# A change to a kernel

A Trainium2 kernel in raw Bass. Each change is traced through the code before it is run; then its result is given, and at the end why.

## The inputs

The reference program's inputs, by name, type and shape:

~~~text
x: float32 [16, 128, 128]
ctx_1024: float32 [16, 128, 128]
fside_Bx16xSxS2_0: float32 [16, 16, 128, 128]
L0_xattn_Wq: float32 [128, 128]
L0_xattn_bq: float32 [128]
L0_xattn_Wk: float32 [128, 128]
L0_xattn_bk: float32 [128]
L0_xattn_Wv: float32 [128, 128]
L0_xattn_bv: float32 [128]
L0_xattn_Wo: float32 [128, 128]
L0_xattn_bo: float32 [128]
L0_ffn_ln1_g: float32 [128]
L0_ffn_ln1_b: float32 [128]
L0_ffn_ln2_g: float32 [128]
L0_ffn_ln2_b: float32 [128]
L0_ffn_wq: float32 [128, 128]
L0_ffn_bq: float32 [128]
L0_ffn_wk: float32 [128, 128]
L0_ffn_bk: float32 [128]
L0_ffn_wv: float32 [128, 128]
L0_ffn_bv: float32 [128]
L0_ffn_wo: float32 [128, 128]
L0_ffn_bo: float32 [128]
L0_ffn_gate_w: float32 [128, 8]
L0_ffn_gate_b: float32 [8]
L0_ffn_w1: float32 [8, 128, 512]
L0_ffn_b1: float32 [8, 512]
L0_ffn_w2: float32 [8, 512, 128]
L0_ffn_b2: float32 [8, 128]
~~~

## The kernel

This version passes the check below. Parts that the changes do not touch are left out, as marked.

~~~python
import numpy as np
from contextlib import ExitStack
import concourse.bass as bass
from concourse import mybir
B, S, D = 16, 128, 128
NH, HD = 16, 8
E, F = 8, 512
FC = F // 128
EPS = 1e-5
SCALE = HD ** -0.5
G = 4
NG = NH // G
PAIR = 2 * S
NPAIR = B // 2
UNROLL = 4
NT = 3
ROWS = NT * NT * HD
KROWS = 96
VC = 32
# ... lines 20 to 25 stand in the diff
    if not isinstance(value, int) or value > 0:
        eng.wait_ge(sem, value)
        if apart is not None and not isinstance(value, int):
            eng.sem_inc(apart, 1)
class Step:
    def __init__(self, eng, layer, t):
        fixed = isinstance(t, int)
        snap = (lambda v: v) if fixed else eng.snap
        self.layer, self.t = layer, t
# ... lines 35 to 39 left out
    def group(self, k, g):
        return self.groups + (B * NG * self.layer + k * NG + g)
    def maxuse(self, k, g):
        return self.maxes + (B * PERM_M * (self.layer - 1) + k * PERM_M + g)
    def pair(self, j):
        return self.t * 2 + (NPAIR * self.layer + j)
# ... lines 46 to 52 stand in the diff
        def sb(name, shape, dt=f32):
            return ctx.enter_context(nc.sbuf_tensor(name, shape, dt))
        def sem(name):
            return ctx.enter_context(nc.semaphore(name))
        x_sb = sb("x_sb", [128, B, D])
        y_sb = sb("y_sb", [128, B, D])
        xn = sb("xn", [128, 2, 2, D])
# ... lines 60 to 63 left out
        ctx_in = sb("ctx_in", [128, 2, 2, D])
        hT = sb("hT", [128, 2, 2, PAIR])
        qk = sb("qk", [128, 2, PAIR])
        rest = sb("rest", [128, 2, PAIR])
        parts = sb("parts", [128, 2, NT, 2, PAIR], bf16)
# ... lines 69 to 74 stand in the diff
        maxT = sb("maxT", [128, 2, 128], bf16)
        outT = sb("outT", [128, 2, NG * S])
        rowsum_inv = sb("rowsum_inv", [128, NH])
        att = sb("att", [128, D])
        attT = sb("attT", [128, S])
# ... lines 80 to 89 left out
        cols = sb("cols", [128, 8])
        xbq_scaled = sb("xbq_scaled", [128, 1])
        rows = sb("rows", [128, 4, D])
        gate_w = sb("gate_w", [128, E])
# ... lines 94 to 102 stand in the diff
        is_best = sb("is_best", [128, B, E])
        expert_no = sb("expert_no", [128, E])
# ... lines 105 to 111 stand in the diff
        mbk = [ctx.enter_context(nc.psum_tensor(f"max_bank{i}", [128, G * S], f32)) for i in range(2)]
# ... lines 113 to 118 stand in the diff
        s_x = sem("x_loaded")
        s_w = sem("weights_loaded")
        s_moe = sem("expert_weights_loaded")
# ... lines 122 to 125 left out
        s_out = sem("out_stored")
        s_pool_const = sem("pool_constants")
# ... lines 128 to 133 left out
        s_xn = sem("xn_ready")
        s_t = sem("transposed")
        s_hT = sem("hT_ready")
        s_qkp = sem("qk_products")
        s_qk = sem("qk_ready")
        s_hi = sem("high_parts")
        s_r1 = sem("first_rest")
        s_mid = sem("middle_parts")
        s_lo = sem("low_parts")
        s_resbias = sem("residual_biased")
        s_vp = sem("v_products")
# ... lines 145 to 148 left out
        s_mparts = sem("max_parts")
        s_e = sem("scores_ready")
# ... lines 151 to 157 left out
        s_atr = sem("attention_transposed")
        s_attT = sem("attT_ready")
        s_oproj = sem("out_projected")
# ... lines 161 to 174 stand in the diff
                st = Step(eng, layer, t)
                for k in range(UNROLL):
                    slot(st, k, last)
# ... lines 178 to 183 stand in the diff
            sp.dma_start(x_sb[:, 0:4, :], xr[:, 0:4, :]).then_inc(s_x, 16)
            sp.dma_start(x_sb[:, 4:B, :], xr[:, 4:B, :]).then_inc(s_x, 16)
            for k in wx:
                sp.dma_start(wx[k][:], a["w_" + k]).then_inc(s_w, 16)
            sp.dma_start(wxo[:].rearrange("p d n -> p (d n)"),
                         bass.AP(tensor=a["w_xo"].tensor, offset=a["w_xo"].offset,
                                 ap=[[0, TQ], [HD * D, TR], [1, HD * D]])).then_inc(s_w, 16)
            sp.dma_start(cols[:], a["cols"]).then_inc(s_w, 16)
# ... lines 192 to 222 left out
            def load_ctx(first, i, pair_no):
                wait(sp, s_t, pair_no - 1)
                sp.dma_start(ctx_in[:, i, :, :],
                             a["ctx"][bass.ds(first, 2)].rearrange("b s d -> s b d")).then_inc(s_ctx[i], 16)
            sp.wait_ge(s_dve_const, 1)
            for layer in (SELF, CROSS, FFN):
                z = Step(sp, layer, 0)
                if layer == CROSS:
                    for n in range(3):
                        load_bias(n, z.batch(n), n, 0)
                    for j in range(2):
                        load_ctx(2 * j, j, z.pair(j))
# ... lines 235 to 242 stand in the diff
                def slot(st, k, last):
                    j = k // 2
                    if layer == CROSS and not (last and k >= 1):
                        load_bias(st.first + (k + 3), st.batch(k + 3), (k + 3) % 4, 0)
                    if k % 2 == 0:
                        if not (last and j == 1):
                            read_stack(layer, st.turn(j + 1), (j + 1) % 2, st.pair(j + 1))
                        if not last:
                            if layer == CROSS:
# ... lines 252 to 262 stand in the diff
            nc.gpsimd.memset(minus_half[:], -0.5).then_inc(s_pool_const, 1)
            nc.gpsimd.memset(causal[:], 0.0).then_inc(s_pool_const, 1)
            nc.gpsimd.memset(pick[:], 0.0).then_inc(s_pool_const, 1)
            nc.gpsimd.memset(in_block[:], 1.0).then_inc(s_pool_const, 1)
            pool.wait_ge(s_pool_const, 5)
            nc.gpsimd.affine_select(out=ident[:], in_=ident[:], compare_op=ALU.not_equal, fill=1.0, base=0,
                                    pattern=[[-1, 128]], channel_multiplier=1).then_inc(s_pool_const, 1)
            nc.gpsimd.affine_select(out=causal[:], in_=causal[:], compare_op=ALU.is_ge, fill=MASKED, base=0,
                                    pattern=[[1, S]], channel_multiplier=-1).then_inc(s_pool_const, 1)
            nc.gpsimd.affine_select(out=pick[:], in_=pick[:], compare_op=ALU.not_equal, fill=1.0, base=0,
                                    pattern=[[-1, NH], [0, S]], channel_multiplier=1).then_inc(s_pool_const, 1)
            nc.gpsimd.affine_select(out=in_block[:], in_=in_block[:], compare_op=ALU.is_ge, fill=0.0, base=0,
                                    pattern=[[-TR, TQ]], channel_multiplier=1).then_inc(s_pool_const, 1)
            pool.wait_ge(s_pool_const, 9)
            nc.gpsimd.affine_select(out=in_block[:], in_=in_block[:], compare_op=ALU.is_ge, fill=0.0, base=TR - 1,
                                    pattern=[[TR, TQ]], channel_multiplier=-1).then_inc(s_pool_const, 1)
            nc.gpsimd.affine_select(out=pick[:], in_=pick[:], compare_op=ALU.not_equal, fill=1.0, base=-NH,
# ... lines 280 to 285 stand in the diff
                nc.gpsimd.tensor_scalar(vareps[:], meanvar[:, :, 1], EPS, None, ALU.add).then_inc(s_ve, 1)
                wait(pool, s_ve, norm_no + 1)
                nc.gpsimd.tensor_tensor(rstd[:], vareps[:], minus_half[:], ALU.pow).then_inc(s_rstd, 1)
            def norm_no(st, j):
                return st.pair(j) if st.layer < FFN else (st.t * 4 + (2 * NPAIR + 2 * j))
            def start_pair(st, j):
# ... lines 292 to 294 left out
                if st.layer != SELF:
# ... lines 296 to 298 left out
                    for s in range(2):
                        r = res[:, st.first + (2 * j + s), :]
                        last = nc.gpsimd.tensor_tensor(r, r, row, ALU.add)
# ... lines 302 to 315 left out
            for layer in (SELF, CROSS, FFN):
# ... lines 317 to 323 left out
                def slot(st, k, last):
# ... lines 325 to 327 left out
                    if k % 2 == 1:
                        if layer == SELF and not (last and j == 1):
                            self_values(st, j + 1)
# ... lines 331 to 341 stand in the diff
                return nc.tensor.matmul(o, lhsT, rhs, start=start, stop=stop, **kw)
            def tr(o, src, stop=True):
                return nc.tensor.matmul(o, src, ident[:], start=True, stop=stop, is_transpose=True)
            def transposes(st, j):
                i = j % 2
                wait(pe, s_xn, st.pair(j) * 2 + 2)
                if st.layer == SELF:
                    wait(pe, s_r1, st.pair(j))
# ... lines 350 to 357 left out
            def qk_products(st, j):
                i, key_side = j % 2, 1 if st.layer == CROSS else 0
                wq, wk = ("xq", "xk") if st.layer == CROSS else ("fq", "fk")
                wait(pe, s_hT, st.pair(j) + 1 - NPAIR)
                mm(pb[:, 0:PAIR], wx[wq][:], hT[:, i, 0, :])
                mm(pb[:, PAIR:2 * PAIR], wx[wk][:], hT[:, i, key_side, :]).then_inc(s_qkp, 1)
            def v_products(st, j):
                i, key_side = j % 2, 1 if st.layer == CROSS else 0
                wv = wx["xv" if st.layer == CROSS else "fv"]
                for s in range(2):
                    last = mm(pb[:, s * S:(s + 1) * S], hT[:, i, key_side, s * S:(s + 1) * S], wv[:])
                last.then_inc(s_vp, 1)
            def score_maxes(st, k, g):
                wait(pe, s_mfree, st.maxuse(k, g) + (1 - 2 + MFREE_CREDIT))
                if g == 0:
                    wait(pe, s_stack[k // 2 % 2], st.turn(k // 2) * READS + READS)
                i, s, bank = k // 2 % 2, k % 2, mbk[(k * PERM_M + g) % 2]
                for h in range(G):
                    last = mm(bank[:, h * S:(h + 1) * S],
                              stack[:, i, 0, g * G + h, s * S:(s + 1) * S], stack[:, i, 1, g * G + h, s * S:(s + 1) * S])
                last.then_inc(s_mp, 1)
            def max_transposed(st, k):
                wait(pe, s_mparts, st.batch(k) + (1 - B))
                wait(pe, s_mfree, st.maxuse(k, NG) + (1 - 2 + MFREE_CREDIT))
                bank = mbk[(k * PERM_M + NG) % 2]
                nc.tensor.transpose(bank[:].bitcast(bf16)[:, 0:128], maxparts[:], identb[:]).then_inc(s_mp, 1)
# ... lines 384 to 419 left out
            def attention_transposed(st, k):
                wait(pe, s_att, st.batch(k) + 1)
                tr(fb[:, 0:S], att[:]).then_inc(s_atr, 1)
            def out_projected(st, k):
# ... lines 424 to 429 left out
                else:
                    wait(pe, s_attT, st.batch(k) + (1 - 2 * B))
# ... lines 432 to 438 stand in the diff
            for layer in (SELF, CROSS, FFN):
                z = Step(pe, layer, 0)
                full = layer != SELF
                for j in range(2):
                    if layer == CROSS and j == 0:
                        pe.wait_ge(s_r1, NPAIR)
                    if layer == FFN and j == 0:
                        pe.wait_ge(s_v, 2 * B)
# ... lines 447 to 449 left out
                    if full:
                        qk_products(z, j)
                        wait(pe, s_qk, z.pair(j) + 1 - NPAIR)
                    if full and j == 0:
                        v_products(z, 0)
                if full:
# ... lines 456 to 530 stand in the diff
                i = j % 2
                wait(act, s_t, st.pair(j) + 1)
                wait(act, s_vp, st.pair(j) - NPAIR - 1)
                if st.layer == CROSS:
                    nc.scalar.copy(hT[:, i, :, :].rearrange("p a k -> p (a k)"), pb[:]).then_inc(s_hT, 1)
                else:
                    nc.scalar.activation(hT[:, i, 0, :], pb[:, 0:PAIR], ACT.Identity,
                                         bias=cols[:, 5:6], scale=cols[:, 4:5]).then_inc(s_hT, 1)
# ... lines 539 to 558 left out
            def middle_parts(st, j):
                i, n = j % 2, 1 if st.layer == SELF else 2
                wait(act, s_r1, st.pair(j) + 1)
                nc.scalar.copy(parts[:, i, 1, 0:n, :], rest[:, 0:n, :]).then_inc(s_mid, 1)
            def exponentials(st, k, g):
                wait(act, s_e, st.group(k, g) + 1)
                wait(act, s_pv, st.group(k, g) + (1 - 4 + PV_CREDIT))
                nc.scalar.activation(probs[:, g, :], sbk[g % 2][:], ACT.Exp,
                                     scale=1.0 if st.layer == CROSS else SCALE).then_inc(s_p, 1)
            def take_out(st, k):
                wait(act, s_pv, st.group(k, NG) + PV_CREDIT)
                wait(act, s_otr, st.batch(k) + (1 - 2 + OTR_CREDIT))
                nc.scalar.copy(outT[:, k % 2, :], obk[k % 2][:]).then_inc(s_oevac, 1)
            def take_attT(st, k):
                wait(act, s_atr, st.batch(k) + (1 - 2 * B))
# ... lines 574 to 579 stand in the diff
                full = layer != SELF
                for j in range(2):
                    if full:
                        take_hT(z, j)
# ... lines 584 to 628 stand in the diff
            nc.vector.memset(vaug[:], 0.0).then_inc(s_chain, 1)
# ... lines 630 to 643 stand in the diff
            def row_stats(src, no):
                wait(dve, s_rstd, no, s_apart_dve)
                for s in range(2):
                    last = nc.vector.bn_stats(stats[:, s, :], src(s))
                last.then_inc(s_stats, 1)
                wait(dve, s_stats, no + 1, s_apart_dve)
                for s in range(2):
                    nc.vector.bn_aggr(meanvar[:, s, :], stats[:, s, :]).then_inc(s_mv, 1)
            def normalise(dst, src, no, sem_done):
                wait(dve, s_mv, no * 2 + 2)
                wait(dve, s_rstd, no + 1)
                for s in range(2):
                    nc.vector.tensor_scalar(dst(s), src(s), meanvar[:, s, 0:1], rstd[:, s:s + 1],
                                            ALU.subtract, ALU.mult).then_inc(sem_done, 1)
# ... lines 658 to 661 left out
            def xn_rows(j):
                return lambda s: xn[:, j % 2, s, :]
# ... lines 664 to 687 left out
            def take_values(st, j):
                wait(dve, s_vp, st.pair(j) + 1 - NPAIR)
                wait(dve, s_pv, (st.pair(j) * 2 - 2) * NG + PV_CREDIT)
                row = rows[:, 0 if st.layer == CROSS else 2, :]
                for s in range(2):
                    nc.vector.tensor_tensor(vaug[:, (2 * j + s) % UNROLL, :, 0:HD],
                                            pb[:, s * S:(s + 1) * S].rearrange("p (h d) -> p h d", d=HD),
                                            row.rearrange("p (h d) -> p h d", d=HD), ALU.add).then_inc(s_v, 1)
# ... lines 696 to 710 left out
            def max_parts(st, k):
                wait(dve, s_mfree, st.maxuse(k, NG) + MFREE_CREDIT)
                nc.vector.tensor_scalar(maxparts[:, 0:NH], rowmax[:], -1.0, None, ALU.mult).then_inc(s_mhi, 1)
                wait(dve, s_mhi, st.batch(k) + (1 - B))
                nc.vector.scalar_tensor_tensor(out=maxparts[:, NH:2 * NH], in0=rowmax[:], scalar=-1.0,
                                               in1=maxparts[:, 0:NH], op0=ALU.mult,
                                               op1=ALU.subtract).then_inc(s_mparts, 1)
# ... lines 718 to 750 left out
            for layer in (SELF, CROSS, FFN):
# ... lines 752 to 755 left out
                for j in range(2):
# ... lines 757 to 760 left out
                    if full and j == 0:
                        take_values(z, 0)
                if full:
                    for g in range(NG):
# ... lines 765 to 834 stand in the diff
    g = {k: np.ascontiguousarray(v) for k, v in inputs.items()}
    x_ = lambda n: g["L0_xattn_" + n]
    f_ = lambda n: g["L0_ffn_" + n]
    arrays = {
        "x": g["x"], "ctx": g["ctx_1024"], "bias": g["fside_Bx16xSxS2_0"],
        "w_xq": x_("Wq").T, "w_xk": x_("Wk").T, "w_xv": x_("Wv").T, "w_xo": x_("Wo").T,
        "w_fq": f_("wq"), "w_fk": f_("wk"), "w_fv": f_("wv"), "w_fo": f_("wo"),
        "cols": np.stack([x_("bq"), x_("bk"), f_("bq"), f_("bk"), f_("ln1_g"), f_("ln1_b"),
# ... lines 843 to 849 stand in the diff
    aps = {k: nc.dram_tensor("in_" + k, v.shape, mybir.dt.from_np(v.dtype), kind="ExternalInput").ap()
           for k, v in arrays.items()}
    out = nc.dram_tensor("out", (B, S, D), mybir.dt.float32, kind="ExternalOutput").ap()
# ... lines 853 to 855 left out
~~~

## The check

Each version is built for the chip and then run in the instruction-level simulator with its race detector on. The run must end, and the outputs must be finite and agree with the reference within bounds. A version can fail by a data race, a semaphore race, a deadlock, NaN or inf, wrong values, a read of memory that it has not written, or a refusal by the build. The simulator fills memory that was never written with NaN and refuses most reads of bytes that still belong to an earlier tile.

## Change 1, to the kernel above

~~~diff
--- before.py
+++ after.py
@@ -20,6 +20,10 @@
 MASKED = -1e30
 TR = D // HD
 TQ = S // TR
+TILE = 128
+NTILES = B * S // TILE + E - 1
+TBUF = 4
+WIDTH = 2 * D + 1
 SELF, CROSS, FFN = 0, 1, 2
 PERM_M = NG + 1
 def wait(eng, sem, value, apart=None):
@@ -46,7 +50,7 @@
     def turn(self, j):
         return self.t + (NPAIR // 2 * self.layer + j // 2)
 def build(nc, a, out):
-    f32, bf16 = mybir.dt.float32, mybir.dt.bfloat16
+    f32, bf16, i32 = mybir.dt.float32, mybir.dt.bfloat16, mybir.dt.int32
     ALU, ACT, AX = mybir.AluOpType, mybir.ActivationFunctionType, mybir.AxisListType
     ctx = ExitStack()
     with ctx:
@@ -69,6 +73,7 @@
         stack = sb("stack", [KROWS, 2, 2, NH, PAIR], bf16)
         vaug = sb("vaug", [128, UNROLL, NH, VC])
         bias_in = sb("bias_in", [128, 4, NH, S])
+        rows_out = bias_in[:].rearrange("p a h k -> p (a h k)")[:, 0:B * WIDTH].rearrange("p (b w) -> p b w", w=WIDTH)
         probs = sb("probs", [128, NG, G * S])
         rowmax = sb("rowmax", [128, NH])
         maxparts = sb("maxparts", [128, 128], bf16)
@@ -94,9 +99,8 @@
         gate_b = sb("gate_b", [128, E])
         w1 = sb("w1", [128, E, F])
         w2 = sb("w2", [128, E, FC, D])
-        b1 = sb("b1", [128, E, FC])
-        b2 = sb("b2", [1, E, D])
-        ones_row = sb("ones_row", [1, S])
+        b1_rows = sb("b1_rows", [128, E, F])
+        b2_rows = sb("b2_rows", [128, E, D])
         hn2T = sb("hn2T", [128, B * S])
         logits = sb("logits", [128, B, E])
         best = sb("best", [128, B])
@@ -105,7 +109,23 @@
         place = sb("place", [128, B, E])
         first_best = sb("first_best", [128, B])
         onehot = sb("onehot", [128, B, E])
-        mid = sb("mid", [128, 2, FC, S])
+        before = sb("before", [128, 128])
+        ones = sb("ones", [128, 128])
+        prefix = sb("prefix", [128, 2, B // 2 + B, E])
+        tile_ends = sb("tile_ends", [128, B])
+        over_end = sb("over_end", [128, E, B])
+        starts = sb("starts", [128, 2, E // 2 + E])
+        place_in = sb("place_in", [128, B, E])
+        position = sb("position", [128, B])
+        position_i = sb("position_i", [128, B], i32)
+        tile_no = sb("tile_no", [128, NTILES])
+        started = sb("started", [1, NTILES, E])
+        tile_expert = sb("tile_expert", [1, NTILES])
+        tile_expert_i = sb("tile_expert_i", [1, NTILES], i32)
+        filler = sb("filler", [128, WIDTH])
+        tile_in = vaug[:].rearrange("p b h c -> p (b h c)")[:, 0:TBUF * WIDTH].rearrange("p (b w) -> p b w", w=WIDTH)
+        hn2T_tile, moe = xn[:, 0, :, :], xn[:, 1, :, :]
+        mid, midT = probs[:, 0:2, :], probs[:, 2:4, :]
         pb = ctx.enter_context(nc.psum_tensor("prep_bank", [128, 512], f32))
         fb = ctx.enter_context(nc.psum_tensor("finish_bank", [128, 512], f32))
         sbk = [ctx.enter_context(nc.psum_tensor(f"score_bank{i}", [128, G * S], f32)) for i in range(2)]
@@ -113,6 +133,7 @@
         obk = [ctx.enter_context(nc.psum_tensor(f"out_bank{i}", [128, NG * S], f32)) for i in range(2)]
         scratch = nc.dram_tensor("parts_scratch", (2, 2, NT, HD, NH, PAIR), bf16, kind="Internal").ap()
         row_elems = NH * PAIR
+        routed = nc.dram_tensor("routed_rows", (NTILES * TILE, WIDTH), f32, kind="Internal").ap()
         WRITES, READS = 2 * NT * 16, (NT + 1) * 16
         s_apart_dve = sem("waited_apart_dve")
         s_apart_pool = sem("waited_apart_pool")
@@ -161,14 +182,27 @@
         s_res = sem("residual_done")
         s_g = sem("gate_products")
         s_hn2 = sem("hn2T_ready")
-        s_rr = sem("residuals_summed")
+        s_copied = sem("rows_copied")
+        s_rr = sem("rows_summed")
         s_chain = sem("gate_chain")
+        s_onehot = sem("choices_ready")
+        s_rank = sem("rank_products")
+        s_route = sem("positions_ready")
+        s_fill = sem("filler_written")
+        s_routed = sem("rows_routed")
+        s_tile = [sem(f"tile_loaded{i}") for i in range(TBUF)]
+        s_stored = [sem(f"tile_stored{i}") for i in range(TBUF)]
+        s_xT = sem("tile_transposed")
+        s_tT = sem("hn2T_tile_ready")
         s_up = sem("hidden_products")
-        s_mid2 = sem("hidden_ready")
+        s_mid2 = sem("hidden_biased")
+        s_midp = sem("hidden_transposed")
+        s_midT = sem("midT_ready")
         s_dn = sem("expert_output")
-        s_acc = sem("expert_added")
+        s_moe_out = sem("moe_ready")
+        s_sum = sem("tile_summed")
         P_CREDIT, PV_CREDIT, OEV_CREDIT, OTR_CREDIT, RES_CREDIT, MFREE_CREDIT = 2, 4, 2, 2, 1, 2
-        DN_CREDIT, ACC_CREDIT = 2, 2
+        SUM_CREDIT, COPY_CREDIT = 1, 1
         block = ctx.enter_context(nc.Block())
         def steps(eng, layer, slot):
             def body(t, last):
@@ -178,6 +212,15 @@
             with eng.Fori(0, B // UNROLL - 1) as t:
                 body(t, False)
             body(B // UNROLL - 1, True)
+        def tile_slots(eng, slot):
+            slot(0, 0)
+            with eng.Fori(0, (NTILES - 3) // TBUF) as t:
+                for k in range(1, TBUF + 1):
+                    slot(eng.snap(t * TBUF + k), k)
+            for s in range(NTILES - 2, NTILES + 1):
+                slot(s, s)
+        def due(s, k, ahead):
+            return 0 <= s + ahead < NTILES if isinstance(s, int) else True
         @block.sync
         def _(sp):
             xr = a["x"].rearrange("b s d -> s b d")
@@ -235,8 +278,11 @@
                 if layer == SELF:
                     sp.dma_start(w1[:], a["w1"].rearrange("e h f -> h e f")).then_inc(s_moe, 16)
                     sp.dma_start(w2[:], a["w2"].rearrange("e (c p) h -> p e c h", p=128)).then_inc(s_moe, 16)
-                    sp.dma_start(b1[:], a["b1"]).then_inc(s_moe, 16)
-                    sp.dma_start(b2[:], a["b2"]).then_inc(s_moe, 16)
+                    sp.dma_start(b1_rows[:], a["b1"].partition_broadcast(128)).then_inc(s_moe, 16)
+                    sp.dma_start(b2_rows[:], a["b2"].partition_broadcast(128)).then_inc(s_moe, 16)
+                    sp.wait_ge(s_pool_const, 18)
+                    sp.dma_start(routed.rearrange("(t p) w -> p t w", p=TILE),
+                                 filler[:].unsqueeze(1).to_broadcast([128, NTILES, WIDTH])).then_inc(s_fill, 16)
                 write_parts(layer, z.turn(0), 0, z.pair(0))
                 read_stack(layer, z.turn(0), 0, z.pair(0))
                 write_parts(layer, z.turn(1), 1, z.pair(1))
@@ -252,11 +298,17 @@
                                 load_ctx(st.first + 2 * (j + 2), j, st.pair(j + 2))
                             write_parts(layer, st.turn(j + 2), j, st.pair(j + 2))
                 steps(sp, layer, slot)
-            outr = out.rearrange("b s d -> s b d")
-            with sp.Fori(0, B // 2) as t:
-                sp.wait_ge(s_acc, t * (2 * E) + (2 * E + ACC_CREDIT))
-                sp.dma_start(outr[:, bass.ds(t * 2, 2), :], x_sb[:, bass.ds(t * 2, 2), :]).then_inc(s_out, 16)
-            sp.wait_ge(s_out, 16 * (B // 2))
+            sp.wait_ge(s_routed, 16 * B)
+            def load_tile(i, buf):
+                wait(sp, s_stored[buf], (i - buf) * (16 // TBUF))
+                sp.dma_start(tile_in[:, buf, :], routed[bass.ds(i * TILE, TILE), :]).then_inc(s_tile[buf], 16)
+            for i in range(TBUF - 1):
+                load_tile(i, i)
+            with sp.Fori(0, (NTILES - TBUF + 1) // TBUF) as t:
+                for k in range(TBUF):
+                    load_tile(sp.snap(t * TBUF + (TBUF - 1 + k)), (TBUF - 1 + k) % TBUF)
+            for i in range(TBUF):
+                sp.wait_ge(s_stored[i], 16 * ((NTILES - 1 - i) // TBUF + 1))
         @block.gpsimd
         def _(pool):
             nc.gpsimd.memset(ident[:], 0.0).then_inc(s_pool_const, 1)
@@ -280,6 +332,17 @@
                                     pattern=[[-1, NH], [0, S]], channel_multiplier=1).then_inc(s_pool_const, 1)
             nc.gpsimd.iota(expert_no[:], pattern=[[1, E]], base=0, channel_multiplier=0,
                            allow_small_or_imprecise_dtypes=True).then_inc(s_pool_const, 1)
+            nc.gpsimd.memset(before[:], 1.0).then_inc(s_pool_const, 1)
+            nc.gpsimd.memset(filler[:], 0.0).then_inc(s_pool_const, 1)
+            nc.gpsimd.iota(tile_ends[:], pattern=[[TILE, B]], base=0, channel_multiplier=0,
+                           allow_small_or_imprecise_dtypes=True).then_inc(s_pool_const, 1)
+            nc.gpsimd.iota(tile_no[:], pattern=[[1, NTILES]], base=0, channel_multiplier=0,
+                           allow_small_or_imprecise_dtypes=True).then_inc(s_pool_const, 1)
+            pool.wait_ge(s_pool_const, 16)
+            nc.gpsimd.affine_select(out=before[:], in_=before[:], compare_op=ALU.is_gt, fill=0.0, base=0,
+                                    pattern=[[1, 128]], channel_multiplier=-1).then_inc(s_pool_const, 1)
+            nc.gpsimd.iota(filler[:].bitcast(i32)[:, 2 * D:WIDTH], pattern=[[0, 1]], base=B * S,
+                           channel_multiplier=1).then_inc(s_pool_const, 1)
             pool.wait_ge(s_w, 16 * 15)
             def inverse_deviation(norm_no):
                 wait(pool, s_mv, norm_no * 2 + 2, s_apart_pool)
@@ -331,11 +394,33 @@
                         if not last:
                             low_parts(st, j + 2)
                 steps(pool, layer, slot)
+            pool.wait_ge(s_e, 2 * B * NG)
+            nc.gpsimd.iota(rows_out.bitcast(i32)[:, :, 2 * D], pattern=[[S, B]], base=0,
+                           channel_multiplier=1).then_inc(s_rr, 1)
             with pool.Fori(0, NPAIR) as t:
                 inverse_deviation(t + 4 * NPAIR)
-                pool.wait_ge(s_hn2, t + 1)
-                last = nc.gpsimd.tensor_tensor(x_sb[:, bass.ds(t * 2, 2), :], x_sb[:, bass.ds(t * 2, 2), :],
-                                               y_sb[:, bass.ds(t * 2, 2), :], ALU.add).then_inc(s_rr, 1)
+                nc.gpsimd.tensor_tensor(rows_out[:, bass.ds(t * 2, 2), D:2 * D], x_sb[:, bass.ds(t * 2, 2), :],
+                                        y_sb[:, bass.ds(t * 2, 2), :], ALU.add).then_inc(s_rr, 1)
+            pool.wait_ge(s_fill, 16)
+            pool.wait_ge(s_rr, NPAIR + 1)
+            pool.wait_ge(s_copied, NPAIR + COPY_CREDIT)
+            pool.wait_ge(s_route, 1)
+            for n in range(B):
+                nc.gpsimd.indirect_dma_start(
+                    out=routed, out_offset=bass.IndirectOffsetOnAxis(ap=position_i[:, n:n + 1], axis=0),
+                    in_=rows_out[:, n, :], in_offset=None).then_inc(s_routed, 16)
+            def store_tile(i, buf):
+                wait(pool, s_sum, i + (1 + SUM_CREDIT), s_apart_pool)
+                nc.gpsimd.indirect_dma_start(
+                    out=out.rearrange("b s d -> (b s) d"),
+                    out_offset=bass.IndirectOffsetOnAxis(ap=tile_in[:, buf, :].bitcast(i32)[:, 2 * D:WIDTH], axis=0),
+                    in_=tile_in[:, buf, D:2 * D], in_offset=None,
+                    bounds_check=B * S - 1, oob_is_err=False).then_inc(s_stored[buf], 16)
+            with pool.Fori(0, NTILES // TBUF) as t:
+                for k in range(TBUF):
+                    store_tile(t * TBUF + k, k)
+            for i in range(NTILES // TBUF * TBUF, NTILES):
+                store_tile(i, i % TBUF)
         @block.tensor
         def _(pe):
             def mm(o, lhsT, rhs, start=True, stop=True, **kw):
@@ -432,7 +517,6 @@
                     mm(fb[:, 0:D], attT[:], wx["fo"][:]).then_inc(s_oproj, 1)
             pe.sem_inc(s_pv, PV_CREDIT)
             pe.sem_inc(s_otr, OTR_CREDIT)
-            pe.sem_inc(s_dn, DN_CREDIT)
             pe.wait_ge(s_pool_const, 12)
             pe.wait_ge(s_dve_const, 4)
             pe.wait_ge(s_w, 16 * 15)
@@ -456,75 +540,101 @@
                     for g in range(NG):
                         score_maxes(z, 0, g)
                     max_transposed(z, 0)
-                for g in range(NG // 2):
-                    scores(z, 0, g)
-                    if full:
-                        score_maxes(z, 1, g)
                 def slot(st, k, last):
                     j = k // 2
-                    more = not (last and k >= UNROLL - 1)
-                    more2 = not (last and k >= UNROLL - 2)
+                    more = not (last and k == UNROLL - 1)
                     next_pair = k % 2 == 1 and not (last and j == 1)
                     pair_after = k % 2 == 0 and not last
-                    for g in range(NG // 2, NG):
-                        add_outputs(st, k, g - 2)
-                        scores(st, k, g)
-                        if full and more:
-                            score_maxes(st, k + 1, g)
+                    scores(st, k, 0)
+                    if full and more:
+                        score_maxes(st, k + 1, 0)
+                    scores(st, k, 1)
+                    if full and more:
+                        score_maxes(st, k + 1, 1)
+                    add_outputs(st, k, 0)
+                    scores(st, k, 2)
+                    if full and more:
+                        score_maxes(st, k + 1, 2)
+                    add_outputs(st, k, 1)
+                    if full and next_pair:
+                        wait(pe, s_qk, st.pair(j + (1 if last else 2)) + (1 - NPAIR))
+                        v_products(st, j + 1)
+                    scores(st, k, 3)
+                    if full and more:
+                        score_maxes(st, k + 1, 3)
                     add_outputs(st, k, 2)
                     if pair_after:
                         if full:
                             wait(pe, s_v, st.batch(2 * (j + 1)))
                         transposes(st, j + 2)
-                    if more:
-                        if full:
-                            max_transposed(st, k + 1)
-                        scores(st, k + 1, 0)
                     add_outputs(st, k, 3)
-                    if full and more2:
-                        score_maxes(st, k + 2, 0)
-                    if more:
-                        scores(st, k + 1, 1)
+                    if full and more:
+                        max_transposed(st, k + 1)
                     out_transposed(st, k)
-                    if full and more2:
-                        score_maxes(st, k + 2, 1)
-                    if full and pair_after:
-                        qk_products(st, j + 2)
-                    if full and next_pair:
-                        wait(pe, s_qk, st.pair(j + (1 if last else 2)) + (1 - NPAIR))
-                        v_products(st, j + 1)
-                    if layer == FFN:
-                        attention_transposed(st, k)
                     if full:
+                        if layer == FFN:
+                            attention_transposed(st, k)
+                        if pair_after:
+                            qk_products(st, j + 2)
                         out_projected(st, k)
                 steps(pe, layer, slot)
             pe.wait_ge(s_v, 3 * B)
             pe.wait_ge(s_res, 3 * B + RES_CREDIT)
-            with pe.Fori(0, NPAIR) as t:
-                pe.wait_ge(s_xn, t * 2 + (3 * B + 2))
-                for s in range(2):
-                    last = tr(pb[:, s * S:(s + 1) * S], xn[:, 0, s, :])
-                last.then_inc(s_t, 1)
-                pe.wait_ge(s_hn2, t + 1)
+            with pe.Fori(0, NPAIR // 2) as t:
+                for i in range(2):
+                    pe.wait_ge(s_xn, t * 4 + (3 * B + 2 + 2 * i))
+                    pe.wait_ge(s_hn2, t * 2 + i)
+                    for s in range(2):
+                        last = tr(pb[:, s * S:(s + 1) * S], xn[:, i, s, :])
+                    last.then_inc(s_t, 1)
+            pe.wait_ge(s_hn2, NPAIR)
             for n in range(B):
                 last = mm(fb[:, n * E:(n + 1) * E], hn2T[:, n * S:(n + 1) * S], gate_w[:])
             last.then_inc(s_g, 1)
+            pe.wait_ge(s_onehot, 1)
+            mm(fb[:, 0:B * E], before[:], onehot[:].rearrange("p b e -> p (b e)"))
+            mm(fb[:, B * E:2 * B * E], ones[:], onehot[:].rearrange("p b e -> p (b e)")).then_inc(s_rank, 1)
+            def expert(i):
+                return pe.value_load(tile_expert_i[0:1, i:i + 1] if isinstance(i, int)
+                                     else tile_expert_i[0:1, bass.ds(i, 1)], min_val=0, max_val=E - 1)
+            def tile_transposed(i, k):
+                wait(pe, s_tile[k % TBUF], (i - k % TBUF) * (16 // TBUF) + 16)
+                wait(pe, s_tT, i - 1)
+                tr((pb, fb)[k % 2][:, 0:S], tile_in[:, k % TBUF, 0:D]).then_inc(s_xT, 1)
+            def hidden(i, k):
+                e = expert(i)
+                wait(pe, s_tT, i + 1)
+                wait(pe, s_mid2, i - 1)
+                mm(sbk[k % 2][:], hn2T_tile[:, k % 2, :], w1[:, bass.ds(e, 1), :].rearrange("p o f -> p (o f)")).then_inc(s_up, 1)
+            def hidden_transposed(i, k):
+                wait(pe, s_mid2, i + 1)
+                wait(pe, s_midT, i - 1)
+                for c in range(FC):
+                    last = tr(mbk[k % 2][:, c * S:(c + 1) * S], mid[:, k % 2, c * 128:(c + 1) * 128])
+                last.then_inc(s_midp, 1)
+            def expert_output(i, k):
+                e = expert(i)
+                wait(pe, s_midT, i + 1)
+                wait(pe, s_moe_out, i + (SUM_CREDIT - 1))
+                for c in range(FC):
+                    last = mm(obk[k % 2][:, 0:D], midT[:, k % 2, c * S:(c + 1) * S],
+                              w2[:, bass.ds(e, 1), c, :].rearrange("p o d -> p (o d)"), start=c == 0, stop=c == FC - 1)
+                last.then_inc(s_dn, 1)
             pe.wait_ge(s_moe, 64)
-            with pe.Fori(0, B) as n:
-                hn = hn2T[:, bass.ds(n * S, S)]
-                def hidden(e):
-                    for c in range(FC):
-                        last = mm(sbk[e % 2][:, c * S:(c + 1) * S], w1[:, e, c * 128:(c + 1) * 128], hn)
-                    last.then_inc(s_up, 1)
-                hidden(0)
-                for e in range(E):
-                    if e + 1 < E:
-                        hidden(e + 1)
-                    pe.wait_ge(s_mid2, n * E + (e + 1))
-                    pe.wait_ge(s_acc, n * E + (e + 1 - 2 + ACC_CREDIT))
-                    for c in range(FC):
-                        mm(obk[e % 2][:, 0:D], mid[:, e % 2, c, :], w2[:, e, c, :], start=c == 0, stop=False)
-                    mm(obk[e % 2][:, 0:D], ones_row[:], b2[:, e, :], start=False).then_inc(s_dn, 1)
+            pe.wait_ge(s_route, 1)
+            tile_transposed(0, 0)
+            tile_transposed(1, 1)
+            hidden(0, 0)
+            def expert_slot(s, k):
+                if due(s, k, 1):
+                    hidden(s + 1, k + 1)
+                if due(s, k, 0):
+                    hidden_transposed(s, k)
+                if due(s, k, 2):
+                    tile_transposed(s + 2, k + 2)
+                if due(s, k, -1):
+                    expert_output(s - 1, k - 1)
+            tile_slots(pe, expert_slot)
         @block.scalar
         def _(act):
             def take_hT(st, j):
@@ -574,6 +684,7 @@
                 nc.scalar.copy(attT[:], fb[:, 0:S]).then_inc(s_attT, 1)
             act.sem_inc(s_p, P_CREDIT)
             act.sem_inc(s_oevac, OEV_CREDIT)
+            act.sem_inc(s_copied, COPY_CREDIT)
             act.wait_ge(s_dve_const, 5)
             for layer in (SELF, CROSS, FFN):
                 z = Step(act, layer, 0)
@@ -584,45 +695,53 @@
                         take_qk(z, j)
                     high_parts(z, j, z.turn(j) * WRITES)
                     middle_parts(z, j)
-                for g in range(NG // 2):
-                    exponentials(z, 0, g)
                 def slot(st, k, last):
                     j = k // 2
-                    more = not (last and k >= UNROLL - 1)
                     pair_after = k % 2 == 0 and not last
-                    parts_due = k % 2 == 1 and not last
+                    exponentials(st, k, 0)
+                    exponentials(st, k, 1)
+                    if k % 2 == 1 and not last:
+                        middle_parts(st, j + 2)
                     exponentials(st, k, 2)
-                    if parts_due and full:
-                        take_qk(st, j + 2)
                     exponentials(st, k, 3)
                     if pair_after and full:
                         take_hT(st, j + 2)
-                    if parts_due and full:
-                        high_parts(st, j + 2, st.turn(j + 2) * WRITES)
                     if pair_after and not full:
                         high_parts(st, j + 2, st.turn(j + 2) * WRITES)
-                    if more:
-                        exponentials(st, k + 1, 0)
                     take_out(st, k)
-                    if more:
-                        exponentials(st, k + 1, 1)
-                    if parts_due:
-                        middle_parts(st, j + 2)
                     if layer == FFN:
                         take_attT(st, k)
+                    if full:
+                        if pair_after:
+                            take_qk(st, j + 2)
+                            high_parts(st, j + 2, st.turn(j + 2) * WRITES)
                 steps(act, layer, slot)
-            with act.Fori(0, NPAIR) as t:
-                act.wait_ge(s_t, t + (3 * NPAIR + 1))
-                nc.scalar.activation(hn2T[:, bass.ds(t * PAIR, PAIR)], pb[:, 0:PAIR], ACT.Identity,
-                                     bias=cols[:, 7:8], scale=cols[:, 6:7]).then_inc(s_hn2, 1)
-            with act.Fori(0, B) as n:
-                for e in range(E):
-                    act.wait_ge(s_up, n * E + (e + 1))
-                    act.wait_ge(s_dn, n * E + (e + 1 - 2 + DN_CREDIT))
-                    for c in range(FC):
-                        last = nc.scalar.activation(mid[:, e % 2, c, :], sbk[e % 2][:, c * S:(c + 1) * S], ACT.Relu,
-                                                    bias=b1[:, e, c:c + 1], scale=1.0)
-                    last.then_inc(s_mid2, 1)
+            act.wait_ge(s_e, 2 * B * NG)
+            with act.Fori(0, NPAIR // 2) as t:
+                for i in range(2):
+                    n = act.snap(t * 2 + i)
+                    act.wait_ge(s_xn, n * 2 + (3 * B + 2))
+                    nc.scalar.copy(rows_out[:, bass.ds(n * 2, 2), 0:D], xn[:, i, :, :]).then_inc(s_copied, 1)
+                    act.wait_ge(s_t, n + (3 * NPAIR + 1))
+                    nc.scalar.activation(hn2T[:, bass.ds(n * PAIR, PAIR)], pb[:, 0:PAIR], ACT.Identity,
+                                         bias=cols[:, 7:8], scale=cols[:, 6:7]).then_inc(s_hn2, 1)
+            def take_tile(i, k):
+                act.wait_ge(s_xT, i + 1)
+                wait(act, s_up, i - 1)
+                nc.scalar.activation(hn2T_tile[:, k % 2, :], (pb, fb)[k % 2][:, 0:S], ACT.Identity,
+                                     bias=cols[:, 7:8], scale=cols[:, 6:7]).then_inc(s_tT, 1)
+            def rectify(i, k):
+                act.wait_ge(s_midp, i + 1)
+                wait(act, s_dn, i - 1)
+                nc.scalar.activation(midT[:, k % 2, :], mbk[k % 2][:], ACT.Relu).then_inc(s_midT, 1)
+            take_tile(0, 0)
+            take_tile(1, 1)
+            def expert_slot(s, k):
+                if due(s, k, 0):
+                    rectify(s, k)
+                if due(s, k, 2):
+                    take_tile(s + 2, k + 2)
+            tile_slots(act, expert_slot)
         @block.vector
         def _(dve):
             nc.vector.memset(stack[64:KROWS, :, :, :, :], 0.0).then_inc(s_dve_const, 1)
@@ -630,14 +749,17 @@
             dve.wait_ge(s_chain, 1)
             nc.vector.memset(vaug[:, :, :, HD:HD + 1], 1.0).then_inc(s_dve_const, 1)
             nc.vector.memset(maxparts[:], 0.0).then_inc(s_dve_const, 1)
-            nc.vector.memset(ones_row[:], 1.0).then_inc(s_chain, 1)
+            nc.vector.memset(ones[:], 1.0).then_inc(s_chain, 1)
+            nc.vector.memset(prefix[:], 0.0).then_inc(s_chain, 1)
+            nc.vector.memset(starts[:], 0.0).then_inc(s_chain, 1)
             dve.wait_ge(s_pool_const, 6)
             nc.vector.tensor_copy(identb[:], ident[:]).then_inc(s_dve_const, 1)
             dve.wait_ge(s_w, 16 * 15)
             nc.vector.tensor_scalar(xbq_scaled[:], cols[:, 0:1], SCALE, None, ALU.mult).then_inc(s_dve_const, 1)
             dve.sem_inc(s_res, RES_CREDIT)
             dve.sem_inc(s_mfree, MFREE_CREDIT)
-            dve.sem_inc(s_acc, ACC_CREDIT)
+            dve.sem_inc(s_moe_out, SUM_CREDIT)
+            dve.sem_inc(s_sum, SUM_CREDIT)
             dve.wait_ge(s_x, 32)
             def norm_no(st, j):
                 return st.pair(j) if st.layer < FFN else (st.t * 4 + (2 * NPAIR + 2 * j))
@@ -765,70 +887,122 @@
                         row_maxes(z, 0, g)
                     max_parts(z, 0)
                     take_maxT(z, 0)
-                    for g in range(NG // 2):
-                        row_maxes(z, 1, g)
                 def slot(st, k, last):
                     j = k // 2
-                    more = not (last and k >= UNROLL - 1)
-                    more2 = not (last and k >= UNROLL - 2)
+                    more = not (last and k == UNROLL - 1)
                     next_pair = k % 2 == 1 and not (last and j == 1)
                     pair_after = k % 2 == 0 and not last
                     rest_due = k % 2 == 1 and not last
+                    if full and more:
+                        row_maxes(st, k + 1, 0)
+                    if rest_due:
+                        first_rest(st, j + 2)
                     if pair_after:
                         norm_stats(st, j + 2)
                     if full and more:
-                        row_maxes(st, k + 1, 2)
+                        row_maxes(st, k + 1, 1)
                     if pair_after:
                         norm_between(st, j + 2)
                     if full and more:
-                        row_maxes(st, k + 1, 3)
-                        max_parts(st, k + 1)
+                        row_maxes(st, k + 1, 2)
+                    if full and next_pair:
+                        take_values(st, j + 1)
                     if pair_after:
                         norm_rows(st, j + 2)
                     if full and more:
+                        row_maxes(st, k + 1, 3)
+                        max_parts(st, k + 1)
                         take_maxT(st, k + 1)
-                    if rest_due:
-                        first_rest(st, j + 2)
-                    if full and more2:
-                        row_maxes(st, k + 2, 0)
                     attention(st, k)
-                    if full and more2:
-                        row_maxes(st, k + 2, 1)
-                    if full and next_pair:
-                        take_values(st, j + 1)
                     if full:
                         residual(st, k)
                 steps(dve, layer, slot)
             dve.wait_ge(s_res, 3 * B + RES_CREDIT)
-            with dve.Fori(0, NPAIR) as t:
-                rows_of = lambda s: y_sb[:, t * 2 + s, :]
-                row_stats(rows_of, t + 4 * NPAIR)
-                dve.wait_ge(s_t, t + 3 * NPAIR)
-                normalise(lambda s: xn[:, 0, s, :], rows_of, t + 4 * NPAIR, s_xn)
-            chain = [2]
+            with dve.Fori(0, NPAIR // 2) as t:
+                for i in range(2):
+                    n = dve.snap(t * 2 + i)
+                    rows_of = lambda s: y_sb[:, n * 2 + s, :]
+                    row_stats(rows_of, n + 4 * NPAIR)
+                    dve.wait_ge(s_t, n + (3 * NPAIR - 1))
+                    dve.wait_ge(s_copied, n + (COPY_CREDIT - 1))
+                    normalise(xn_rows(i), rows_of, n + 4 * NPAIR, s_xn)
+            chain = [4]
             def link(ins):
                 chain[0] += 1
                 ins.then_inc(s_chain, 1)
                 dve.wait_ge(s_chain, chain[0])
+            over_b = lambda t: t.unsqueeze(1).to_broadcast([128, B, E])
+            over_e = lambda t: t.unsqueeze(2).to_broadcast([128, B, E])
             dve.wait_ge(s_g, 1)
-            over_b = lambda t: t[:].unsqueeze(1).to_broadcast([128, B, E])
-            over_e = lambda t: t[:].unsqueeze(2).to_broadcast([128, B, E])
             link(nc.vector.tensor_tensor(logits[:], fb[:, 0:B * E].rearrange("p (b e) -> p b e", e=E),
-                                         over_b(gate_b), ALU.add))
+                                         over_b(gate_b[:]), ALU.add))
             link(nc.vector.tensor_reduce(best[:], logits[:], AX.X, ALU.max))
-            link(nc.vector.tensor_tensor(is_best[:], logits[:], over_e(best), ALU.is_equal))
-            link(nc.vector.tensor_scalar(is_best[:], is_best[:], -float(E), float(E), ALU.mult, ALU.add))
-            link(nc.vector.tensor_tensor(place[:], is_best[:], over_b(expert_no), ALU.add))
+            link(nc.vector.tensor_tensor(is_best[:], logits[:], over_e(best[:]), ALU.is_equal))
+            link(nc.vector.scalar_tensor_tensor(out=place[:], in0=is_best[:], scalar=-float(E), in1=over_b(expert_no[:]),
+                                                op0=ALU.mult, op1=ALU.add))
             link(nc.vector.tensor_reduce(first_best[:], place[:], AX.X, ALU.min))
-            link(nc.vector.tensor_tensor(onehot[:], over_b(expert_no), over_e(first_best), ALU.is_equal))
-            dve.wait_ge(s_rr, NPAIR)
-            with dve.Fori(0, B) as n:
-                r = x_sb[:, n, :]
-                for e in range(E):
-                    dve.wait_ge(s_dn, n * E + (e + 1 + DN_CREDIT))
-                    dve.wait_ge(s_acc, n * E + (e + ACC_CREDIT))
-                    nc.vector.scalar_tensor_tensor(out=r, in0=obk[e % 2][:, 0:D], scalar=onehot[:, n, e:e + 1],
-                                                   in1=r, op0=ALU.mult, op1=ALU.add).then_inc(s_acc, 1)
+            nc.vector.scalar_tensor_tensor(
+                out=onehot[:], in0=over_e(first_best[:]), scalar=float(E), in1=over_b(expert_no[:]),
+                op0=ALU.add, op1=ALU.is_equal).then_inc(s_onehot, 1)
+            dve.wait_ge(s_rank, 1)
+            half_b, half_e = B // 2, E // 2
+            link(nc.vector.tensor_copy(prefix[:, 0, half_b:, :],
+                                       fb[:, B * E:2 * B * E].rearrange("p (b e) -> p b e", e=E)))
+            i, step = 0, 1
+            while step < B:
+                link(nc.vector.tensor_tensor(prefix[:, 1 - i, half_b:, :], prefix[:, i, half_b:, :],
+                                             prefix[:, i, half_b - step:half_b - step + B, :], ALU.add))
+                i, step = 1 - i, step * 2
+            link(nc.vector.tensor_tensor(over_end[:], prefix[:, i, half_b + B - 1, :].unsqueeze(2).to_broadcast([128, E, B]),
+                                         tile_ends[:].unsqueeze(1).to_broadcast([128, E, B]), ALU.is_gt))
+            link(nc.vector.tensor_reduce(starts[:, 0, half_e:], over_end[:], AX.X, ALU.add))
+            j, step = 0, 1
+            while step < E:
+                link(nc.vector.tensor_tensor(starts[:, 1 - j, half_e:], starts[:, j, half_e:],
+                                             starts[:, j, half_e - step:half_e - step + E], ALU.add))
+                j, step = 1 - j, step * 2
+            start = starts[:, j, half_e - 1:half_e - 1 + E]
+            link(nc.vector.tensor_tensor(place_in[:], fb[:, 0:B * E].rearrange("p (b e) -> p b e", e=E),
+                                         prefix[:, i, half_b - 1:half_b - 1 + B, :], ALU.add))
+            link(nc.vector.scalar_tensor_tensor(out=place[:], in0=over_b(start), scalar=float(TILE), in1=place_in[:],
+                                                op0=ALU.mult, op1=ALU.add))
+            link(nc.vector.tensor_tensor(place_in[:], place[:], onehot[:], ALU.mult))
+            link(nc.vector.tensor_reduce(position[:], place_in[:], AX.X, ALU.add))
+            link(nc.vector.tensor_copy(position_i[:], position[:]))
+            link(nc.vector.tensor_tensor(started[:], tile_no[0:1, :].unsqueeze(2).to_broadcast([1, NTILES, E]),
+                                         starts[0:1, j, half_e - 1:half_e - 1 + E].unsqueeze(1).to_broadcast([1, NTILES, E]),
+                                         ALU.is_ge))
+            link(nc.vector.tensor_reduce(tile_expert[:], started[:], AX.X, ALU.add))
+            nc.vector.tensor_scalar(tile_expert_i[:], tile_expert[:], -1.0, None, ALU.add).then_inc(s_route, 1)
+            dve.wait_ge(s_route, 1)
+            dve.wait_ge(s_moe, 64)
+            def expert(i):
+                return dve.value_load(tile_expert_i[0:1, i:i + 1] if isinstance(i, int)
+                                      else tile_expert_i[0:1, bass.ds(i, 1)], min_val=0, max_val=E - 1)
+            def hidden_biased(i, k):
+                e = expert(i)
+                dve.wait_ge(s_up, i + 1)
+                wait(dve, s_midp, i - 1)
+                nc.vector.tensor_tensor(mid[:, k % 2, :], sbk[k % 2][:],
+                                        b1_rows[:, bass.ds(e, 1), :].rearrange("p o f -> p (o f)"),
+                                        ALU.add).then_inc(s_mid2, 1)
+            def tile_summed(i, k):
+                e = expert(i)
+                dve.wait_ge(s_dn, i + 1)
+                wait(dve, s_sum, i + (SUM_CREDIT - 1))
+                nc.vector.tensor_tensor(moe[:, k % 2, :], obk[k % 2][:, 0:D],
+                                        b2_rows[:, bass.ds(e, 1), :].rearrange("p o d -> p (o d)"),
+                                        ALU.add).then_inc(s_moe_out, 1)
+                dve.wait_ge(s_moe_out, i + (1 + SUM_CREDIT))
+                r = tile_in[:, k % TBUF, D:2 * D]
+                nc.vector.tensor_tensor(r, r, moe[:, k % 2, :], ALU.add).then_inc(s_sum, 1)
+            hidden_biased(0, 0)
+            def expert_slot(s, k):
+                if due(s, k, 1):
+                    hidden_biased(s + 1, k + 1)
+                if due(s, k, -1):
+                    tile_summed(s - 1, k - 1)
+            tile_slots(dve, expert_slot)
 def kernel(**inputs):
     import concourse.bacc as bacc
     from concourse.bass_utils import run_bass_kernel_spmd
@@ -843,7 +1017,7 @@
                           f_("ln2_g"), f_("ln2_b")], axis=1),
         "xbv": x_("bv"), "xbo": x_("bo"), "fbv": f_("bv"), "fbo": f_("bo"),
         "gate_w": f_("gate_w"), "gate_b": f_("gate_b"), "w1": f_("w1"), "w2": f_("w2"),
-        "b1": f_("b1").reshape(E, FC, 128).transpose(2, 0, 1), "b2": f_("b2").reshape(1, E, D),
+        "b1": f_("b1"), "b2": f_("b2"),
     }
     arrays = {k: np.ascontiguousarray(v) for k, v in arrays.items()}
     nc = bacc.Bacc("TRN2", target_bir_lowering=False, num_devices=1)
~~~

### Trace

1. The diff, hunk by hunk.
- New constants: TILE = 128, NTILES = 16 + 7 = 23, TBUF = 4, WIDTH = 257.
- New aliases: `rows_out` over `bias_in`, `tile_in` over `vaug`, `hn2T_tile` and `moe` over `xn`, `mid` and `midT` over `probs`.
- `b1`, `b2`, `ones_row` give way to `b1_rows`, `b2_rows`. Routing tables and the DRAM tensor `routed` are added.
- New semaphores and credits; `tile_slots` and `due` drive the expert pipeline.
- SP: fills `routed`, loads tiles, waits on `s_stored`.
- Pool: new constants, token ids, residual sum into `rows_out`, indirect scatters; its wait on `s_hn2` is removed.
- PE, ACT, DVE: attention slots reordered; last norm double-buffered in `xn`; routed experts through `pb`, `fb`, `sbk`, `mbk`, `obk`.
- Host: `b1`, `b2` not reshaped.

2. Shapes. `rows_out` needs 16·257 = 4112 of 8192 floats; `tile_in` needs 1028 of 2048. Net SBUF growth is about 19 KiB per partition. Lines 60–63 and 80–89 are left out, so no total can be formed.

3. `s_pool_const`. The old count ends at 12, matching `pe.wait_ge(s_pool_const, 12)`. Four more give 16, Pool waits for 16, two more give 18, which SP waits for. Could one of increments 13–16 stand in for the twelfth? They come from the same Pool queue, and the Trainium skill (GPSIMD Engine Reference) says each Q7 core is strict in order only for itself while an instruction completes when all eight cores finish. With each core in order, instruction 13 cannot complete before 12. Closed. `s_chain`: vaug 1, ones 2, prefix 3, starts 4, so `chain = [4]` agrees.

4. `bias_in` reused as `rows_out`. Pool and ACT wait for `s_e >= 2*B*NG` = 128, the end of CROSS scores. Whether FFN also reads `bias_in` is in left-out lines; the printed `load_bias` calls are CROSS only. ACT reaches its copy after the FFN exponentials, whose waits reach 192. The three writers use disjoint columns 0:128, 128:256 and 256. The scatter waits for `s_rr >= 9` (iota plus 8 sums), `s_copied >= 9` (credit plus 8), `s_fill` and `s_route`. Counts match.

5. Removed Pool wait on `s_hn2`. The sum reads `x_sb` and `y_sb` after `inverse_deviation`, which waits on `s_mv`. DVE raises that only after `dve.wait_ge(s_res, 3 * B + RES_CREDIT)`. The output no longer overwrites an input, so this closes.

6. Last norm. DVE trip n waits for `s_t >= n + 23` and `s_copied >= n`.
- n = 2: `s_t >= 25` is transpose 0, `s_copied >= 2` is copy 0, both readers of `xn[:, 0]`.
- n = 7: 30 and 7, transpose 5 and copy 5.
- PE trip n waits for `s_xn >= 50 + 2n` and `s_hn2 >= n`, so `pb` is free.
- The gate waits for `s_hn2 >= 8`.

7. `fb` in routing. Rank matmuls wait for `s_onehot`, which follows the linked read of the logits. Both have `start=True` on disjoint columns 0:128 and 128:256. The second clears bits, not data, and neither accumulates. `tile_transposed(1, 1)` writes `fb` after `s_route`, which follows all `fb` reads.

8. Routing arithmetic. `place = e − 8·is_best`, the minimum plus 8 is the first best. The prefix uses steps 1, 2, 4, 8 over an 8-wide zero pad, and the exclusive view starts at 7, a zero. `over_end` counts ceil(count/128). `starts` has pad 4 and steps 1, 2, 4. Positions stay below 23·128. `tile_expert` is the count of starts ≤ tile, minus 1, within 0..7, and an empty expert yields to the next one with the same start. Filler rows carry ids ≥ 2048, above `bounds_check` 2047.

9. `tile_slots`. Slot 0, a loop of (23−3)//4 = 5 trips giving s = 1..20, then 21, 22, 23. In the loop s+2 ≤ 22 and s−1 ≥ 0, so `due` is rightly true, and k ≡ s mod 4. SP loads 0–2, then 20//4 = 5 trips load 3..22. Load 4 waits `s_stored[0] >= 16`, load 22 waits `s_stored[2] >= 80`. Final waits are 96, 96, 96, 80, matching 6, 6, 6, 5 stores.

10. Deadlock? PE slot s needs load s+2, which needs store s−2, which needs `tile_summed(s-2)`, which needs `expert_output(s-2)` from PE slot s−1. DVE issues `hidden_biased(s+1)` before `tile_summed(s-1)`, and PE issues `hidden(s+1)` first. ACT's `rectify(s)` waits for `s_dn >= s-1`, from PE slot s−1. No cycle appears.

11. Buffer reuse. `sbk` is guarded by `s_mid2 >= i-1`, `mid` by `s_midp >= i-1`, `mbk` by `s_midT >= i-1`, `midT` by `s_dn >= i-1`, `hn2T_tile` by `s_up >= i-1`, `pb`/`fb` by `s_tT >= i-1`. `obk` is guarded by `s_moe_out >= i`, the credit plus tiles 0..i−2. `moe` is guarded by `s_sum >= i` likewise. `tile_summed` reads `tile_in` after `s_dn`, which descends from PE's wait on `s_tile`. The first load follows `s_routed >= 256`, long after the last readers of `vaug` and `xn`.

12. Register offsets on PE. In the old loop the moving operand was `hn2T[:, bass.ds(n * S, S)]`. Now `w1` and `w2` with `bass.ds(e, 1)` are again `rhs`, while `lhsT` stays static. `midT` slices are [f, token] against `w2` [f, d], which fits. The min and max bounds make `e` in range. Whether the builder takes `value_load` on PE and DVE, the Trainium skill does not say.

13. Register waits. The helper adds `sem_inc(apart)` after a register-valued wait, which points to a hazard of adjacent waits on the same engine. New adjacent pairs such as `wait(pe, s_tT, i + 1)`, `wait(pe, s_mid2, i - 1)` have the form of `normalise`, on two different semaphores. In `tile_summed`, waits on `s_sum` and `s_moe_out` are separated by an instruction. What triggers the need is not printed, so it stays open.

14. Reordered attention slots. PE moves `v_products(j+1)` to mid-slot at odd k, after `s_qk` for pair j+2; ACT's `take_qk(j+2)` now ends the even slot, after PE's `qk_products`. `transposes` at even k waits for `s_v >= batch(2(j+1))`, batches through 2j+1. At k = 2, `st.batch(4)` covers values of pair 1, taken at k = 1, so `pb` is free. ACT's `take_hT` wait, `s_vp >= pair − 9`, for CROSS pair 10 is 1, met in the prologue. SELF: PE's wait `s_r1 >= pair(j+2)` for pair 2 needs 2 from the prologue, and for pair 3 at k = 2 it needs `first_rest(2)` at DVE k = 1, which needs `high_parts(2)` from ACT k = 0. Maxes alternate in matching order on PE and DVE. `scores`, `add_outputs` and `first_rest` are left out.

15. Weighing. No printed line gives a certain fault. The open risks are SBUF space, the builder's handling of the new instructions, and hidden waits in the reordered slots. The riskiest new access is the reload of `tile_in` over a tile whose ids and rows a scatter still reads. It is closed by `wait(sp, s_stored[buf], (i - buf) * (16 // TBUF))`, one semaphore per buffer. The forecast is a pass, with refusal or a race as the next candidates.

Verdict before the run: it passes the check (chance of passing: 57 in 100).

### Result

The version passed the check.

## Why change 1 passed

A near version failed with a data race:

~~~text
PsumBankConflict: PSUM bank conflict (core 0): Activation READ(prep_bank) and the earlier PE WRITE(prep_bank) both use PSUM bank 0, partitions 0-31, and nothing orders them: the earlier instruction is PE instruction #3620 and engine Activation is only synchronized with PE instructions through #3619.
Prior Instruction I-3790 :  PE Matmult wait:S[tile_loaded1]>=16 out=[dt.float32@prep_bank_set+128:[[512, 128], [1, 128]]] in=[dt.float32@ident_set:[[128, 128], [1, 128]], dt.float32@vaug_set+257:[[2048, 128], [1, 128]]] start_tensor_calc=True stop_tensor_calc=True is_transpose=True tile_size=(128, 128) tile_position=(0, 0)  update:S[tile_transposed]++1
[cut]
~~~

From that version to this one:

~~~diff
--- before.py
+++ after.py
@@ -601,5 +601,5 @@
                 wait(pe, s_tile[k % TBUF], (i - k % TBUF) * (16 // TBUF) + 16)
                 wait(pe, s_tT, i - 1)
-                tr(pb[:, k % 2 * S:(k % 2 + 1) * S], tile_in[:, k % TBUF, 0:D]).then_inc(s_xT, 1)
+                tr((pb, fb)[k % 2][:, 0:S], tile_in[:, k % TBUF, 0:D]).then_inc(s_xT, 1)
             def hidden(i, k):
                 e = expert(i)
@@ -729,5 +729,5 @@
                 act.wait_ge(s_xT, i + 1)
                 wait(act, s_up, i - 1)
-                nc.scalar.activation(hn2T_tile[:, k % 2, :], pb[:, k % 2 * S:(k % 2 + 1) * S], ACT.Identity,
+                nc.scalar.activation(hn2T_tile[:, k % 2, :], (pb, fb)[k % 2][:, 0:S], ACT.Identity,
                                      bias=cols[:, 7:8], scale=cols[:, 6:7]).then_inc(s_tT, 1)
             def rectify(i, k):
~~~

The tightest place is the PSUM double buffer of the tile transposes. `tile_transposed` itself waits on ACT only for `s_tT >= i - 1`, which covers `take_tile` up to tile i−2, so the transpose of tile 1, which PE issues before any `hidden`, may overlap ACT's read of tile 0. That is safe because both sides index `(pb, fb)[k % 2][:, 0:S]`: `prep_bank` and `finish_bank` are separate [128, 512] fp32 tensors, one bank each, and neighbouring tiles alternate.

The near version used `pb[:, k % 2 * S:(k % 2 + 1) * S]`, two column ranges of one bank. Its message names I-3790, which waits `tile_loaded1 >= 16`, reads `vaug_set+257` and writes `prep_bank_set+128`: `tile_transposed(1, 1)`, whose `s_tT` wait has value 0 and is skipped by `wait`. The ACT read is likely `take_tile(0, 0)`, which waits only `s_xT >= 1`.

The rule comes from the Trainium skill, "PSUM — Partial Sum Buffer": two engines on one bank and quadrant collide even at different addresses; the message agrees. Borrowing `fb` is closed by `pe.wait_ge(s_route, 1)`, raised after the linked read of `fb` into `place_in`. The near version on a chip: not run; the simulator pass settles nothing there.

The trace in hindsight. Step 11 ("`pb`/`fb` by `s_tT >= i-1`") with step 7 decided it, though neither said that this wait suffices only because the two are different banks. Step 2's growth figure is wrong: by the printed shapes the added tensors take 26392 bytes per partition and the removed ones 8832, so the net is 17560 bytes, about 17 KiB and not 19, which changed nothing in the verdict. Step 4 (FFN readers of `bias_in`) and step 14 (`scores`, `add_outputs`, `first_rest`, the prologue count of `s_r1`) rested on left-out lines; step 13 guessed at the purpose of `apart`. The result settles, for the build and the simulator, SBUF space (step 2), `value_load` on PE and DVE (step 12), the adjacent register waits (step 13) and the reordered slots (step 14). Step 15 ranked the `tile_in` reload riskiest; the near version broke at the transpose bank instead.

To carry over. Where a PE write and an ACT or DVE read are double-buffered in PSUM with a wait that reaches two tiles back, check that the two buffers lie in different banks (or quadrants), not in column ranges of one bank.
